# A change to a kernel

A Trainium2 kernel in Tile for eight cores. Each change is traced through the code before it is run; then its result is given, and at the end why.

## The reference

~~~python
import numpy as np
import jax
import jax.numpy as jnp
def _softmax(x, axis=-1):
    return jax.nn.softmax(x, axis=axis)
def _gelu(x):
    return jax.nn.gelu(x, approximate=True)
def _silu(x):
    return jax.nn.silu(x)
def _sigmoid(x):
    return jax.nn.sigmoid(x)
def _layernorm(x, axis=-1, eps=1e-05):
    m = jnp.mean(x, axis=axis, keepdims=True)
    v = jnp.var(x, axis=axis, keepdims=True)
    return (x - m) / jnp.sqrt(v + eps)
def _scatter_add(tgt, idx, src, axis=0):
    return tgt.at[idx].add(src)
def _segment_sum(src, seg, n):
    return jax.ops.segment_sum(src, seg, n)
kernel_name = 'mk_metaformer_d1_conv_nchw512_r2_04bee0'
def setup_float32(seed: int=0):
    np.random.seed(seed)
    _w = jnp.asarray
    def _rec_inputs():
        import jax
        import jax.numpy as jnp
        _gk = jax.random.key(0)
        x = 1.508e-05 + 1 * jax.random.normal(jax.random.fold_in(_gk, 1), (8, 256, 64, 64), jnp.float32)
        return x
    x = _rec_inputs()
    def _L0_conv_setup():
        import jax, jax.numpy as jnp
        import numpy as np
        CHANNELS = [256, 128, 64, 32]
        key = jax.random.key(0)
        x = jax.random.normal(key, (8, 256, 64, 64), dtype=jnp.float32)
        return {'x': x, 'ind': 0}
    _L0_conv_all = _L0_conv_setup()
    _L0_conv_in = {k: v for k, v in _L0_conv_all.items() if k in ()}
    del _L0_conv_all
    def _L0_ffn_setup():
        import jax, jax.numpy as jnp
        import numpy as np
        MARK_AX, OP_ADD, OP_SUB = (0, 1, 2)
        ALU_LO, ALU_HI = (16, 32)
        AX_CARRY_LO, AX_CARRY_HI = (48, 32)
        OPCODE_BASE = 40
        OUTPUT_LO, OUTPUT_HI, CARRY = (64, 72, 80)
        NIB_A, NIB_B, OP_START = (0, 1, 10)
        RESULT, CARRY_OUT = (50, 101)
        GE_POS, GE_DIM = (8, 80)
        OPC_ADD, OPC_SUB = (25, 26)
        B, S, D = (8, 2048, 256)
        def _decode_nibble(x, base):
            return jnp.argmax(x[..., base:base + 16] > 0.5, axis=-1).astype(x.dtype)
        def _pipeline(h, W, b):
            for i in range(3):
                h = jnp.einsum('bspd,od->bspo', h, W[i]) + b[i]
                if i < 2:
                    h = jax.nn.relu(h)
            return h
        key = jax.random.key(0)
        kx, k1, k2, k3, k4 = jax.random.split(key, 5)
        x_bd = jax.random.uniform(kx, (B, S, D), dtype=jnp.float32)
        Wa = jax.random.normal(k1, (3, GE_DIM, GE_DIM), dtype=jnp.float32) * 0.05
        ba = jax.random.normal(k2, (3, GE_DIM), dtype=jnp.float32) * 0.05
        Ws = jax.random.normal(k3, (3, GE_DIM, GE_DIM), dtype=jnp.float32) * 0.05
        bs = jax.random.normal(k4, (3, GE_DIM), dtype=jnp.float32) * 0.05
        return {'x_bd': x_bd, 'Wa': Wa, 'ba': ba, 'Ws': Ws, 'bs': bs}
    _L0_ffn_all = _L0_ffn_setup()
    _L0_ffn_in = {k: v for k, v in _L0_ffn_all.items() if k in ('Wa', 'ba', 'Ws', 'bs')}
    del _L0_ffn_all
    return {'x': x, 'L0_ffn_Wa': _L0_ffn_in['Wa'], 'L0_ffn_ba': _L0_ffn_in['ba'], 'L0_ffn_Ws': _L0_ffn_in['Ws'], 'L0_ffn_bs': _L0_ffn_in['bs']}
def reference_float32(x, L0_ffn_Wa, L0_ffn_ba, L0_ffn_Ws, L0_ffn_bs):
    import jax
    import jax.numpy as jnp
    def _L0_conv_ref(x, ind):
        import jax, jax.numpy as jnp
        import numpy as np
        CHANNELS = [256, 128, 64, 32]
        C = CHANNELS[ind]
        assert x.shape[1] == C
        kernel = jnp.full((C, 1, 3, 3), 1.0 / 9.0, dtype=x.dtype)
        out = jax.lax.conv_general_dilated(x, kernel, window_strides=(1, 1), padding=((1, 1), (1, 1)), feature_group_count=C, dimension_numbers=('NCHW', 'OIHW', 'NCHW'))
        return out
    def _L0_ffn_ref(x_bd, Wa, ba, Ws, bs):
        import jax, jax.numpy as jnp
        import numpy as np
        MARK_AX, OP_ADD, OP_SUB = (0, 1, 2)
        ALU_LO, ALU_HI = (16, 32)
        AX_CARRY_LO, AX_CARRY_HI = (48, 32)
        OPCODE_BASE = 40
        OUTPUT_LO, OUTPUT_HI, CARRY = (64, 72, 80)
        NIB_A, NIB_B, OP_START = (0, 1, 10)
        RESULT, CARRY_OUT = (50, 101)
        GE_POS, GE_DIM = (8, 80)
        OPC_ADD, OPC_SUB = (25, 26)
        B, S, D = (8, 2048, 256)
        def _decode_nibble(x, base):
            return jnp.argmax(x[..., base:base + 16] > 0.5, axis=-1).astype(x.dtype)
        def _pipeline(h, W, b):
            for i in range(3):
                h = jnp.einsum('bspd,od->bspo', h, W[i]) + b[i]
                if i < 2:
                    h = jax.nn.relu(h)
            return h
        x = x_bd
        Bsz, seq, _ = x.shape
        x_ge = jnp.zeros((Bsz, seq, GE_POS, GE_DIM), dtype=x.dtype)
        x_ge = x_ge.at[..., 0, NIB_A].set(_decode_nibble(x, ALU_LO))
        x_ge = x_ge.at[..., 1, NIB_A].set(_decode_nibble(x, ALU_HI))
        x_ge = x_ge.at[..., 0, NIB_B].set(_decode_nibble(x, AX_CARRY_LO))
        x_ge = x_ge.at[..., 1, NIB_B].set(_decode_nibble(x, AX_CARRY_HI))
        x_ge = x_ge.at[..., :, OP_START + OPC_ADD].set(x[..., OPCODE_BASE + OPC_ADD][..., None])
        x_ge = x_ge.at[..., :, OP_START + OPC_SUB].set(x[..., OPCODE_BASE + OPC_SUB][..., None])
        mark = x[..., MARK_AX] > 0.5
        m_add = mark & (x[..., OP_ADD] > 0.5)
        m_sub = mark & ~(x[..., OP_ADD] > 0.5) & (x[..., OP_SUB] > 0.5)
        active = (m_add | m_sub).astype(x.dtype)
        y_add = _pipeline(x_ge, Wa, ba)
        y_sub = _pipeline(x_ge, Ws, bs)
        y = jnp.where(m_add[..., None, None], y_add, jnp.where(m_sub[..., None, None], y_sub, x_ge))
        res_lo = jnp.clip(jnp.round(y[..., 0, RESULT]), 0, 15).astype(jnp.int32)
        res_hi = jnp.clip(jnp.round(y[..., 1, RESULT]), 0, 15).astype(jnp.int32)
        oh_lo = jax.nn.one_hot(res_lo, 16, dtype=x.dtype) * active[..., None]
        oh_hi = jax.nn.one_hot(res_hi, 16, dtype=x.dtype) * active[..., None]
        carry = (jnp.round(y[..., 1, CARRY_OUT]) > 0.5).astype(x.dtype) * active
        out = x
        out = out.at[..., OUTPUT_LO:OUTPUT_LO + 16].add(2.0 * oh_lo)
        out = out.at[..., OUTPUT_HI:OUTPUT_HI + 16].add(2.0 * oh_hi)
        out = out.at[..., CARRY].add(carry)
        return out
    def _gn(v, G=32, eps=1e-05):
        B_, C_, H_, W_ = v.shape
        g = v.reshape(B_, G, C_ // G, H_, W_)
        m = jnp.mean(g, axis=(2, 3, 4), keepdims=True)
        s = jnp.var(g, axis=(2, 3, 4), keepdims=True)
        return ((g - m) / jnp.sqrt(s + eps)).reshape(v.shape)
    def _ln_c(v, eps=1e-06):
        m = jnp.mean(v, axis=1, keepdims=True)
        s = jnp.var(v, axis=1, keepdims=True)
        return (v - m) / jnp.sqrt(s + eps)
    def _ln_t(v, eps=1e-05):
        m = jnp.mean(v, axis=-1, keepdims=True)
        s = jnp.var(v, axis=-1, keepdims=True)
        return (v - m) / jnp.sqrt(s + eps)
    def _to_tokens(v):
        B_, C_, H_, W_ = v.shape
        return v.reshape(B_, C_, H_ * W_).transpose(0, 2, 1)
    def _from_tokens(t, like):
        B_, C_, H_, W_ = like.shape
        return t.transpose(0, 2, 1).reshape(B_, C_, H_, W_)
    x = x + _L0_conv_ref(_ln_c(x), 0)
    t = _to_tokens(x)
    t = t + _L0_ffn_ref(_ln_t(t), L0_ffn_Wa, L0_ffn_ba, L0_ffn_Ws, L0_ffn_bs)
    x = _from_tokens(t, x)
    return x
_drawn_inputs = setup_float32
def setup_float32(seed=0):
    import zlib
    import numpy as np
    out = dict(_drawn_inputs(seed))
    spreads = {}
    factors = {}
    for name, (base, spread) in spreads.items():
        noise = np.random.default_rng([zlib.crc32(name.encode()), seed]).standard_normal(out[name].shape)
        drawn = base * np.exp(spread * noise) if base else spread * noise
        out[name] = jnp.asarray(drawn.astype(out[name].dtype))
    for name, factor in factors.items():
        out[name] = (out[name] * factor).astype(out[name].dtype)
    return out
def setup_inputs():
    return {k: jnp.asarray(v).astype(jnp.bfloat16) for k, v in setup_float32(0).items()}
def reference(**inputs):
    out = reference_float32(**{k: v.astype(jnp.float32) for k, v in inputs.items()})
    return jax.tree.map(lambda v: v.astype(jnp.bfloat16), out)
~~~

## The kernel

This version passes the check below.

~~~python
import numpy as np
import ml_dtypes
from concourse import mybir, bass
from concourse.libnrt import PhysicalAddress, get_dma_mask_from_physical, logical_to_physical_core_id
F32 = mybir.dt.float32
BF = mybir.dt.bfloat16
ACTF = mybir.ActivationFunctionType
OP = mybir.AluOpType
LOADS = [0, 2, 4, 8, 16, 32]
UNITS = [(0, 1), (1, 2)] + [(a, a + 2) for a in range(2, 32, 2)]
CHUNKS = [0, 2] + list(range(4, 33, 4))
DECODE = [(0, 8, "Pool"), (8, 16, "Pool"), (16, 24, "Pool"), (24, 32, "DVE")]
FFN_AFTER = {8: [("d", 0)], 16: [("d", 1), ("g", 0)], 18: [("g", 1), ("p", 0)], 22: [("g", 2)], 24: [("d", 2), ("g", 3), ("p", 1)],
             26: [("g", 4)], 30: [("d", 3), ("g", 5), ("p", 2), ("g", 6), ("g", 7), ("p", 3)]}
PIECES = [(0, 8), (8, 16), (16, 24), (24, 32)]
NB = 7
XN = 12
AHEAD = 0.05
EARLY = 0.5
LEAD = 21
LAT = {("PE", "PE"): 0.0, ("PE", "ACT"): 0.2, ("PE", "DVE"): 0.2, ("ACT", "ACT"): 0.03, ("Pool", "Pool"): 0.105, ("ACT", "Pool"): 0.1}
MAGIC = 12582912.0
def input_shard_spec():
    return {"x": (("core_a", "core_b", "hbm"), None, None, None)}
def _tables():
    p = np.arange(128)
    row, col = p // 64, p % 64
    near = np.abs(col[:, None] - col[None, :]) <= 1
    b_self = near
    b_prev = near & (row[:, None] == 1) & (row[None, :] == 0)
    b_next = near & (row[:, None] == 0) & (row[None, :] == 1)
    ident = np.eye(128)
    nib = np.broadcast_to((16 - np.arange(16))[None, :], (128, 16))
    idx = np.broadcast_to(np.arange(1, 17)[None, :], (128, 16))
    return np.concatenate([b_self, b_prev, b_next, ident, nib, idx], axis=1).astype(ml_dtypes.bfloat16)
def _rows():
    r = np.zeros((1, 789))
    for n in range(2):
        for pos in range(2):
            for k in range(4):
                r[0, (2 * n + pos) * 128 + 32 * k + 6 * n + 5] = 1.0
        r[0, 512 + 34 + 80 + 81 * n] = 1.0
    return r.astype(ml_dtypes.bfloat16)
class Planner:
    def __init__(self):
        self.ops = []
        self.banks = {}
    def add(self, eng, dur, deps, fn, prio, acq=None):
        engs = eng if isinstance(eng, tuple) else (eng,)
        durs = dur if isinstance(dur, tuple) else (dur,) * len(engs)
        self.ops.append(dict(e=dict(zip(engs, durs)), deps=[d for d in deps if d is not None], fn=fn, prio=prio, acq=acq))
        return len(self.ops) - 1
    def users(self, bank_op, ops):
        self.banks.setdefault(bank_op, set()).update(ops)
    def run(self):
        n = len(self.ops)
        end, where = [None] * n, [None] * n
        free = {}
        left = list(range(n))
        order = []
        slots = [0.0] * NB
        n_t = n_f = 0
        held = {}
        t_left = sum(o["acq"] == "T" for o in self.ops)
        of_bank = {}
        for b, us in self.banks.items():
            for u in us:
                of_bank.setdefault(u, []).append(b)
        waiting = {b: set(us) for b, us in self.banks.items()}
        def slot(kind, wanted):
            if not slots or (kind == "T" and wanted and n_t >= NB - 1) or (kind == "F" and t_left and n_f):
                return None
            return min(slots)
        wanted = False
        while left:
            cand = {}
            for i in left:
                o = self.ops[i]
                if any(end[d] is None for d in o["deps"]):
                    continue
                base = 0.0
                if o["acq"]:
                    wanted |= o["acq"] == "F"
                    base = slot(o["acq"], wanted)
                    if base is None:
                        continue
                for g, dur in o["e"].items():
                    r = base
                    for d in o["deps"]:
                        r = max(r, end[d] + LAT.get((where[d], g), 0.13))
                    cand.setdefault(g, []).append((max(r, free.get(g, 0.0)), o["prio"], i, dur))
            best = None
            for g, c in cand.items():
                t0 = min(c)[0]
                pick = min((q for q in c if q[0] <= t0 + (EARLY if q[1] < 25 else AHEAD)), key=lambda q: (q[1], q[0], q[2]))
                if best is None or pick[0] < best[0][0]:
                    best = (pick, g)
            (s, _, i, dur), g = best
            end[i], where[i] = s + dur, g
            if g != "DMA":
                free[g] = end[i]
            if self.ops[i]["acq"]:
                slots.remove(min(slots))
                held[i] = self.ops[i]["acq"]
                t_left -= held[i] == "T"
                n_t += held[i] == "T"
                n_f += held[i] == "F"
            for b in of_bank.get(i, ()):
                waiting[b].discard(i)
                if not waiting[b]:
                    slots.append(max(end[u] for u in self.banks[b]) + 0.15)
                    n_t -= held[b] == "T"
                    n_f -= held[b] == "F"
            order.append((s, len(order), i, g))
            left.remove(i)
        W=4.0
        for g in ("PE","ACT","DVE"):
            b={}
            for s, _, i, gg in order:
                if gg==g: b[int(s//W)]=b.get(int(s//W),0)+self.ops[i]["e"][g]
            print("PLAN",g,' '.join(f"{int(100*b.get(w,0)/W):3d}" for w in range(20)), sum(b.values()))
        for s, _, i, g in sorted(order):
            if self.ops[i]["fn"]:
                self.ops[i]["fn"](g)
        return max(end)
def kernel(tc, ins, outs):
    nc = tc.nc
    x, out = ins["x"], outs[0]
    xv = x[:, :, :, :].rearrange("b (h p) r c -> p h (b r c)", h=2)
    ov = out[:, :, :, :].rearrange("b k r c -> k b (r c)")
    weights = (ins["L0_ffn_Wa"], ins["L0_ffn_Ws"])
    biases = (ins["L0_ffn_ba"], ins["L0_ffn_bs"])
    tab_dram = nc.inline_tensor(_tables(), name="tables")
    row_dram = nc.inline_tensor(_rows(), name="rows")
    NCK = len(CHUNKS) - 1
    with tc.sbuf_pool(name="big", bufs=1) as big, tc.sbuf_pool(name="ring", bufs=3) as ring, \
            tc.psum_pool(name="ps", bufs=1) as ps:
        land = big.tile([128, 8, 8192], BF, name="land")
        landF = big.tile([128, 8, 1024], BF, name="landF")
        xs = big.tile([128, 2, 4096], BF, name="xs")
        xn = big.tile([128, 12, 256], BF, name="xn")
        tab = big.tile([128, 544], BF, name="tab")
        jc = big.tile([128, 2, 256], BF, name="jc")
        mcol = big.tile([128, 1], BF, name="mcol")
        bits = big.tile([128, 32, 64], BF, name="bits")
        s32 = big.tile([128, 32, 32], BF, name="s32")
        base = big.tile([128, 32, 6], BF, name="base")
        feat = big.tile([128, 8, 4, 32], BF, name="feat")
        m_sb = big.tile([128, 32], F32, name="m_sb")
        ssq = big.tile([128, 2, 32], F32, name="ssq")
        junk = [big.tile([128, 256], BF, name=f"junk{i}") for i in range(4)]
        pw = big.tile([80, 2, 2, 81], BF, name="pw")
        w2n = big.tile([81, 277], BF, name="w2n")
        bcol = big.tile([80, 2, 3], BF, name="bcol")
        apad = big.tile([81, 2, 2, 128], BF, name="apad")
        w1t = big.tile([128, 324], BF, name="w1t")
        wz = big.tile([128, 128], BF, name="wz")
        w1 = big.tile([128, 4, 324], BF, name="w1")
        w2 = big.tile([128, 4, 81], BF, name="w2")
        w3 = big.tile([81, 6], BF, name="w3")
        mk = big.tile([128, 2, 32], BF, name="mk")
        act = big.tile([128, 32], F32, name="act")
        ft = big.tile([128, 8, 128], BF, name="ft")
        h2s = [big.tile([81, 2, 512], BF, name=f"h2{i}") for i in range(3)]
        h1 = [big.tile([128, 3, 512], BF, name=f"h1{i}") for i in range(3)]
        bself, bprev, bnext = tab[:, 0:128], tab[:, 128:256], tab[:, 256:384]
        ident, nibw, idx16 = tab[:, 384:512], tab[:, 512:528], tab[:, 528:544]
        own = land[:, 0, :]
        banks, pair = {}, {}
        misc = ps.tile([128, 512], F32, name="misc")
        mps = misc[:, 0:32]
        yps = misc[:, 64:256].rearrange("p (t n k) -> p t n k", n=2, k=3)
        nc.vector.memset(wz[:], 0.0)
        nc.vector.memset(jc[:], -1.0 / 256)
        warm = wz[:].unsqueeze(1).to_broadcast([128, 4, 128])
        nc.vector.memset(mcol[:], 1.0 / 256)
        nc.vector.memset(apad[:], 0.0)
        nc.vector.memset(w2n[:], 0.0)
        nc.vector.memset(base[:, :, 5:6], 1.0)
        hot = ring.tile([128, 1], F32, name="hot")
        nc.scalar.activation(out=hot[:], in_=wz[:, 0:1], func=ACTF.Sqrt)
        def load(i):
            a, b = LOADS[i] * 128, LOADS[i + 1] * 128
            nc.sync.dma_start(out=xs[:, :, a:b], in_=xv[:, :, a:b])
        load(0)
        load(1)
        nc.sync.dma_start(out=tab[:], in_=tab_dram[:, :])
        for i in range(2, len(LOADS) - 2):
            load(i)
        for n in range(2):
            wv = weights[n][:, :, :].rearrange("l o d -> o l d")
            nc.sync.dma_start(out=pw[:, n, :, 0:80], in_=wv[:, 0:3:2, :])
            nc.sync.dma_start(out=w2n[0:80, 34 + 81 * n:114 + 81 * n], in_=wv[:, 1, :])
            nc.sync.dma_start(out=bcol[:, n, :], in_=biases[n][:, :].rearrange("l o -> o l"), allow_slow_non_contiguous=True)
        load(len(LOADS) - 2)
        nc.sync.dma_start(out=apad[80:81].rearrange("p n q c -> p (n q c)"), in_=row_dram[:, 0:512])
        nc.sync.dma_start(out=w2n[80:81, :], in_=row_dram[:, 512:789])
        for h, off in ((0, -160), (0, 96), (1, -32)):
            nc.gpsimd.affine_select(out=jc[:, h, :], in_=jc[:, h, :], pattern=[[1, 256]], compare_op=OP.not_equal,
                                    fill=255.0 / 256, base=off, channel_multiplier=-1)
        P = Planner()
        t_load, t = [], 2.6
        for i in range(len(LOADS) - 1):
            t += 0.2 * (LOADS[i + 1] - LOADS[i]) + (0.42 if i == 2 else 0.0)
            if i == len(LOADS) - 2:
                t_weights = P.add("DMA", t - 2.0, [], None, 0)
            t_load.append(P.add("DMA", t, [], None, 0))
        uses = [0]
        def take():
            uses[0] += 1
            return uses[0], []
        def bank(b):
            if b not in banks:
                banks[b] = ps.tile([128, 512], F32, name="T", bufs=NB)
            return banks[b][:]
        def px(t, n=1):
            v = bank(pair[t]).rearrange("p (a c) -> p a c", a=2)
            return v[:, t % 2 if t > 1 else 0, :] if n == 1 else v
        def bc(ap, n, m):
            return ap.unsqueeze(2).to_broadcast([128, n, m])
        def spans(a, b):
            m = (a // (XN) + 1) * XN
            return [(a, b)] if b <= m else [(a, m), (m, b)]
        def sl(a, b):
            return slice(a % (XN), a % (XN) + b - a)
        def warmup(_):
            for i in range(6):
                nc.tensor.matmul(misc[:], lhsT=wz[:], rhs=warm, start=True, stop=True, skip_group_check=True)
        P.add("PE", 2.5, [], warmup, -1)
        sends = []
        tin, xns, mcps, fins, convs, touts, evacs = {}, {}, {}, {}, [], [], []
        def stage_tin(a, b):
            k = take()[0]
            for t in range(a, b):
                pair[t] = k
            ld = t_load[[i for i in range(len(LOADS) - 1) if LOADS[i] <= b - 1][-1]]
            def f(_):
                for j in range(b - a):
                    c = (a + j) * 128
                    for h in range(2):
                        nc.tensor.matmul(px(a + j), lhsT=xs[:, h, c:c + 128], rhs=jc[:, h, :],
                                         start=(j == 0 and h == 0), stop=True, skip_group_check=True)
            c = P.add("PE", 0.25 * (b - a), [ld], f, 10 * a - LEAD, acq="T")
            for t in range(a, b):
                tin[t] = c
        nsq = [0]
        def square(k, t, deps, prio):
            def f(_):
                nsq[0] += 1
                nc.scalar.activation(out=junk[nsq[0] % 4][:], in_=px(t), func=ACTF.Square, accum_out=ssq[:, k, t:t + 1])
            return P.add("ACT", 0.36, deps, f, prio)
        small = {}
        def stage_a(a, b):
            n, pr = b - a, 10 * a - LEAD
            sq = [square(0, t, [tin[t]], pr) for t in range(a, b)]
            st = {}
            def fsq(_):
                st["s"] = ring.tile([128, 2, 4], F32, name="sa", bufs=6)
                nc.scalar.activation(out=st["s"][:, 0, 0:n], in_=ssq[:, 0, a:b], func=ACTF.Sqrt, scale=81.0 / 256, bias=81e-6)
            c = P.add("ACT", 0.1, sq, fsq, pr)
            c = P.add("DVE", 0.08, [c], lambda _: nc.vector.reciprocal(st["s"][:, 1, 0:n], st["s"][:, 0, 0:n]), pr)
            lo = a
            while lo < b:
                hi = min(b, lo // 2 * 2 + 2)
                prev = [convs[i] for i, (p, q) in enumerate(UNITS[:len(convs)]) if p - 1 < hi - XN and lo - XN < q + 1]
                def fx(_, lo=lo, hi=hi):
                    if hi - lo == 2:
                        nc.vector.tensor_tensor(xn[:, sl(lo, hi), :], px(lo, 2), bc(st["s"][:, 1, lo - a:hi - a], 2, 256), OP.mult)
                    else:
                        nc.vector.tensor_tensor(xn[:, lo % (XN), :], px(lo), st["s"][:, 1, lo - a:hi - a].to_broadcast([128, 256]), OP.mult)
                d = P.add("DVE", 0.07 + 0.267 * (hi - lo), [c] + prev, fx, pr)
                for t in range(lo, hi):
                    xns[t] = d
                lo = hi
        mlast = []
        def means(a, b, prio):
            ld = t_load[[i for i in range(len(LOADS) - 1) if LOADS[i] < b][-1]]
            def mm(_):
                for t in range(a, b):
                    for h in range(2):
                        nc.tensor.matmul(mps[:, t:t + 1], lhsT=xs[:, h, t * 128:t * 128 + 128], rhs=mcol[:],
                                         start=(h == 0), stop=(h == 1), skip_group_check=True)
            c = P.add("PE", 0.055 * (b - a), [ld] + mlast, mm, prio)
            mlast[:] = [P.add("DVE", 0.07, [c], lambda _: nc.vector.tensor_copy(m_sb[:, a:b], mps[:, a:b]), prio)]
            for t in range(a, b):
                mcps[t] = mlast[0]
        def slots(t0, t1):
            a, b = [q for q in PIECES if q[0] <= t0 < q[1]][0]
            v = s32[:, a:b, :].rearrange("p (i k) f -> p k i f", k=4)
            m = (b - a) // 4
            if (t0, t1) == (a, b):
                return v
            k, i = divmod(t0 - a, m)
            if t1 - t0 <= m:
                return v[:, k, i:i + t1 - t0, :]
            return v[:, k:k + (t1 - t0) // m, :, :]
        def S(t):
            return xs[:, :, t * 128:(t + 1) * 128]
        def stage_b(a, b):
            n, pr = b - a, 10 * a
            def conv(_):
                def mm(lo, hi, w, off):
                    for q0, q1 in spans(lo + off, hi + off):
                        o0 = q0 - off
                        o = px(o0, 2) if q1 - q0 == 2 else px(o0)
                        r = xn[:, sl(q0, q1), :] if q1 - q0 == 2 else xn[:, q0 % (XN), :]
                        nc.tensor.matmul(o, lhsT=w, rhs=r, start=False, stop=True, skip_group_check=True)
                mm(a, b, bself, 0)
                if max(a, 1) < b:
                    mm(max(a, 1), b, bprev, -1)
                mm(a, min(b, 31), bnext, 1)
            cvs = [P.add("PE", 0.35 * n, [xns[t] for t in range(max(a - 1, 0), min(b + 1, 32))], conv, pr)]
            convs.append(cvs[-1])
            sq = [square(1, t, cvs, pr) for t in range(a, b)]
            st = {}
            def fsq(_):
                st["s"] = ring.tile([128, 4, 2], F32, name="sb", bufs=6)
                nc.scalar.activation(out=st["s"][:, 0, 0:n], in_=ssq[:, 1, a:b], func=ACTF.Sqrt, scale=0.25 / 256, bias=0.25e-5)
            thr = P.add("ACT", 0.1, sq, fsq, pr)
            rc = P.add("DVE", 0.08, [thr], lambda _: nc.vector.reciprocal(st["s"][:, 1, 0:n], st["s"][:, 0, 0:n]), pr)
            g = P.add("DVE", 0.07, [rc], lambda _: nc.vector.tensor_scalar(st["s"][:, 2, 0:n], st["s"][:, 1, 0:n], 0.5, 1.0, OP.mult, OP.add), pr)
            def pv(lo, hi):
                return px(a, 2)[:, :, lo:hi] if n == 2 else px(a)[:, lo:hi].unsqueeze(1)
            cmp = OP.is_le if [q for q in DECODE if q[0] <= a < q[1]][0][2] == "Pool" else OP.is_gt
            bt = P.add("DVE", 0.07 + 0.067 * n, [thr], lambda _: nc.vector.tensor_tensor(
                bits[:, a:b, :], pv(160, 224), bc(st["s"][:, 0, 0:n], n, 64), cmp), pr + 2)
            uu = P.add("DVE", 0.075, [rc], lambda _: nc.vector.tensor_tensor(
                base[:, a:b, 3:5], pv(225, 227), bc(st["s"][:, 1, 0:n], n, 2), OP.mult), pr + 2)
            def fs(g_):
                for j in range(n):
                    gg, mm, t = st["s"][:, 2, j:j + 1], m_sb[:, a + j:a + j + 1], px(a + j).rearrange("p (h c) -> p h c", h=2)
                    if g_ == "ACT":
                        nc.scalar.activation(out=S(a + j), in_=t, func=ACTF.Identity, scale=gg, bias=mm)
                    else:
                        nc.vector.scalar_tensor_tensor(S(a + j), t, gg, mm.unsqueeze(2).to_broadcast([128, 2, 128]), OP.mult, OP.add)
            ss = [P.add(("DVE", "ACT") if a >= 4 else "DVE", (0.40 * n, 0.45 * n) if a >= 4 else 0.4 * n,
                        [g, mcps[a], mcps[b - 1], bt, uu], fs, pr)]
            fins[(a, b)] = [bt, uu] + ss
            view = lambda: bank(pair[a]).bitcast(BF)[:, 0:512].rearrange("p (h c) -> p h c", h=2)
            def tout(_):
                O = view()
                for j in range(n):
                    for h in range(2):
                        nc.tensor.transpose(O[:, h, j * 128:(j + 1) * 128], S(a + j)[:, h, :], ident)
            to = P.add("PE", 0.11 * n, ss, tout, pr)
            touts.append(to)
            c0, c1 = [c for c in zip(CHUNKS, CHUNKS[1:]) if c[0] <= a < c[1]][0]
            o0 = (a - c0) * 128
            evacs.append(P.add(("DVE", "ACT"), (0.07 + 0.134 * n, 0.05 + 0.213 * n), [to], lambda g: copy(
                g, own[:, c0 * 256:c1 * 256].rearrange("p (h c) -> p h c", h=2)[:, :, o0:o0 + n * 128], view()[:, :, 0:n * 128]), pr))
            P.users(tin[a], evacs[-1:])
            if b == c1:
                kc = CHUNKS.index(c0)
                P.add("Pool", 0.3, evacs[-1:], lambda _: sends[0](kc), -1)
        def weight_prep(prio):
            res = []
            wk = misc[:, 64:388]
            cols = lambda n, pos, f: apad[0:80, n, pos, 6 * n + f::32]
            wide = lambda v: v.to_broadcast([80, 4])
            w = []
            clear = P.add("Pool", 1.1, [], lambda _: nc.gpsimd.memset(w1[:], 0.0), 30)
            def pool(dur, f, d=(t_weights,)):
                w.append(P.add("Pool", dur, list(d), lambda _: f(), prio))
                return w[-1]
            for n in range(2):
                p0 = pw[:, n, 0, :]
                pool(0.13, lambda n=n, p0=p0: nc.gpsimd.tensor_copy(cols(n, 0, 0), wide(p0[:, 0:1])))
                pool(0.13, lambda n=n, p0=p0: nc.gpsimd.tensor_copy(cols(n, 0, 2), wide(p0[:, 1:2])))
                pool(0.15, lambda n=n, p0=p0: nc.gpsimd.tensor_tensor(cols(n, 1, 1), wide(p0[:, 0:1]), wide(p0[:, 1:2]), OP.add))
                for pos in range(2):
                    pool(0.18, lambda n=n, p0=p0, pos=pos: nc.gpsimd.tensor_scalar(
                        apad[0:80, n, pos, :].rearrange("p (k c) -> p k c", k=4)[:, :, 6 * n + 3:6 * n + 5],
                        p0[:, 35:37].unsqueeze(1).to_broadcast([80, 4, 2]), 0.5, None, OP.mult))
                pool(0.13, lambda n=n: nc.gpsimd.tensor_copy(apad[0:80, n, :, 6 * n + 5::32], bcol[:, n, 0:1].unsqueeze(1).to_broadcast([80, 2, 4])))
            pool(0.13, lambda: nc.gpsimd.tensor_copy(w2n[0:80, 114:196:81], bcol[:, :, 1]))
            pool(0.13, lambda: nc.gpsimd.tensor_copy(pw[:, :, 1, 80], bcol[:, :, 2]))
            def step(mm, dur, ev, evd):
                c = P.add("PE", dur, w + mlast, lambda _: mm(), prio)
                c = P.add(("DVE", "ACT"), evd, [c], ev, prio)
                mlast[:] = [c]
                res.append(c)
            def mm1():
                for pos in range(2):
                    for n in range(2):
                        c = (2 * pos + n) * 81
                        nc.tensor.matmul(wk[:, c:c + 81], lhsT=apad[:, n, pos, :], rhs=ident[0:81, 0:81], start=True, stop=True, skip_group_check=True)
            step(mm1, 0.2, lambda g: copy(g, w1t[:], wk), (0.41, 0.32))
            for k in range(4):
                res.append(pool(0.42, lambda k=k: nc.gpsimd.tensor_copy(w1[32 * k:32 * k + 32, k, :], w1t[32 * k:32 * k + 32, :]), (mlast[0], clear)))
            def tr():
                for i, (lo, hi) in enumerate(((34, 162), (162, 277), (0, 115), (115, 196))):
                    nc.tensor.matmul(wk[0:hi - lo, 81 * i:81 * i + 81], lhsT=w2n[:, lo:hi], rhs=ident[0:81, 0:81],
                                     start=True, stop=True, skip_group_check=True)
            def ev(g):
                for lo, hi, rows in ((0, 1, 128), (1, 3, 115), (3, 4, 81)):
                    copy(g, w2[0:rows, lo:hi, :], wk[0:rows, 81 * lo:81 * hi].rearrange("p (i c) -> p i c", c=81))
            step(tr, 0.2, ev, (0.55, 0.5))
            def tr3():
                for n in range(2):
                    nc.tensor.matmul(wk[0:81, 80 * n:80 * n + 80], lhsT=pw[:, n, 1, :], rhs=ident[0:80, 0:80],
                                     start=True, stop=True, skip_group_check=True)
            def ev3(g):
                v = wk[0:81, 0:160].rearrange("p (n c) -> p n c", n=2)
                copy(g, w3[:, 0:2], v[:, :, 50])
                copy(g, w3[:, 2:6].rearrange("p (n c) -> p n c", n=2), v[:, :, 50:80:29])
            step(tr3, 0.1, ev3, (0.15, 0.15))
            return res
        def copy(g, o, i):
            if g == "ACT":
                nc.scalar.activation(out=o, in_=i, func=ACTF.Copy)
            else:
                nc.vector.tensor_copy(o, i)
        def decode(a, b, eng, deps, prio):
            return (decode_pool if eng == "Pool" else decode_dve)(a, b, deps, prio)
        def to_feat(a, b, fs, prio):
            bb = take()[0]
            i0, i1 = a // 4, b // 4
            pt = lambda: bank(bb).bitcast(BF)[:, 0:128 * (i1 - i0)].rearrange("p (i c) -> p i c", c=128)
            def tr(_):
                for i in range(i0, i1):
                    nc.tensor.transpose(pt()[:, i - i0, :], feat[:, i, :, :].rearrange("p k f -> p (k f)"), ident)
            c0_ = c = P.add("PE", 0.06 * (i1 - i0), fs, tr, prio, acq="F")
            c = P.add(("ACT", "DVE"), (0.05 + (i1 - i0) * 0.107, 0.07 + (i1 - i0) * 0.134), [c], lambda g: copy(g, ft[:, i0:i1, :], pt()), prio)
            P.users(c0_, [c])
            return c
        def decode_pool(a, b, deps, prio):
            n = b - a
            cell = {}
            def op(cols, f, d):
                return P.add("Pool", 0.14 + 0.0022 * n * cols, d, lambda _: f(), prio)
            tt = nc.gpsimd.tensor_tensor
            V, Z = (lambda lo, hi, st=1: cell["v"][:, 0:n, lo:hi:st]), (lambda lo, hi, st=1: cell["z"][:, 0:n, lo:hi:st])
            def f0():
                cell["v"] = ring.tile([128, 8, 45], BF, name="pv", bufs=1)
                cell["z"] = ring.tile([128, 8, 45], BF, name="pz", bufs=1)
                cell["t"] = ring.tile([128, 8, 12], BF, name="pt", bufs=1)
                tt(Z(0, 24), bits[:, a:b, 16:64:2], bits[:, a:b, 17:64:2], OP.mult)
            z = op(24, f0, deps + prev_decode[:1])
            v = op(24, lambda: tt(V(0, 24), bits[:, a:b, 16:64:2], Z(0, 24), OP.add), [z])
            lo, m = 0, 24
            while m > 3:
                hi, h = lo + m, m // 2
                t = op(h, lambda lo=lo, hi=hi, h=h: tt(cell["t"][:, 0:n, 0:h], Z(lo, hi, 2), V(lo + 1, hi, 2), OP.mult), [z, v])
                z = op(h, lambda lo=lo, hi=hi, h=h: tt(Z(hi, hi + h), Z(lo, hi, 2), Z(lo + 1, hi, 2), OP.mult), [z])
                v = op(h, lambda lo=lo, hi=hi, h=h: tt(V(hi, hi + h), V(lo, hi, 2), cell["t"][:, 0:n, 0:h], OP.add), [t])
                lo, m = hi, h
            z = op(3, lambda: nc.gpsimd.tensor_scalar(cell["t"][:, 0:n, 0:3], Z(42, 45), -1.0, 1.0, OP.mult, OP.add), [z])
            def fp():
                cell["p"] = ring.tile([128, 8, 4], BF, name="pp", bufs=1)
                nc.gpsimd.tensor_scalar(cell["p"][:, 0:n, 0:3], bits[:, a:b, 0:3], -1.0, 1.0, OP.mult, OP.add)
            p = op(3, fp, deps)
            e0 = op(1, lambda: tt(mk[:, 0, a:b], cell["p"][:, 0:n, 0], cell["p"][:, 0:n, 1], OP.mult), [p])
            e1 = op(1, lambda: tt(cell["p"][:, 0:n, 3], cell["p"][:, 0:n, 0], cell["p"][:, 0:n, 2], OP.mult), [p])
            c = op(3, lambda: tt(base[:, a:b, 0:3], V(42, 45), cell["t"][:, 0:n, 0:3], OP.mult), [z, v])
            e1 = op(1, lambda: tt(mk[:, 1, a:b], cell["p"][:, 0:n, 3], bits[:, a:b, 1], OP.mult), [e1])
            op(1, lambda: tt(act[:, a:b], mk[:, 0, a:b], mk[:, 1, a:b], OP.add), [e0, e1])
            ff = feat[:].rearrange("p i k f -> p (i k) f")
            fs = [op(6, lambda m=m: tt(ff[:, a:b, 6 * m:6 * m + 6], base[:, a:b, :], mk[:, m, a:b].unsqueeze(2).to_broadcast([128, n, 6]), OP.mult),
                     [c, e0, e1]) for m in range(2)]
            return to_feat(a, b, fs, prio)
        def decode_dve(a, b, deps, prio):
            n = b - a
            cell = {}
            def chain(dur, f, d):
                return P.add("DVE", dur, d, lambda _: f(), prio)
            def f0():
                cell["q"] = ring.tile([128, 8, 3, 16], BF, name="qt", bufs=1)
                nc.vector.tensor_tensor(cell["q"][:, 0:n], bits[:, a:b, 16:64].rearrange("p t (k i) -> p t k i", k=3),
                                        nibw.unsqueeze(1).unsqueeze(1).to_broadcast([128, n, 3, 16]), OP.mult)
            c = chain(0.07 + n * 48 / 1920, f0, deps + prev_decode)
            for w in (8, 4, 2, 1):
                def fm(w=w):
                    q = cell["q"][:, 0:n]
                    nc.vector.tensor_tensor(q[:, :, :, 0:w], q[:, :, :, 0:w], q[:, :, :, w:2 * w], OP.max)
                c = chain(0.07 + n * 3 * w / 1920, fm, [c])
            def fz():
                cell["z"] = ring.tile([128, 8, 3], BF, name="z", bufs=1)
                nc.vector.tensor_scalar(cell["z"][:, 0:n], cell["q"][:, 0:n, :, 0], 0.0, 16.0, OP.is_gt, OP.mult)
            c = chain(0.08, fz, [c])
            c = chain(0.1, lambda: nc.vector.tensor_tensor(base[:, a:b, 0:3], cell["z"][:, 0:n], cell["q"][:, 0:n, :, 0], OP.subtract), [c])
            e0 = chain(0.08, lambda: nc.vector.tensor_tensor(mk[:, 0, a:b], bits[:, a:b, 0], bits[:, a:b, 1], OP.mult), deps)
            def f2():
                cell["m"] = ring.tile([128, 8], BF, name="ms0", bufs=1)
                nc.vector.tensor_tensor(cell["m"][:, 0:n], bits[:, a:b, 0], bits[:, a:b, 2], OP.mult)
            e1 = chain(0.08, f2, deps + prev_decode)
            e1 = chain(0.08, lambda: nc.vector.scalar_tensor_tensor(mk[:, 1, a:b], bits[:, a:b, 1], 0.5, cell["m"][:, 0:n], OP.is_lt, OP.mult), [e1])
            chain(0.08, lambda: nc.vector.tensor_tensor(act[:, a:b], mk[:, 0, a:b], mk[:, 1, a:b], OP.add), [e0, e1])
            ff = feat[:].rearrange("p i k f -> p (i k) f")
            fs = []
            for m in range(2):
                fs.append(chain(0.17, lambda m=m: nc.vector.tensor_tensor(
                    ff[:, a:b, 6 * m:6 * m + 6], base[:, a:b, :], mk[:, m, a:b].unsqueeze(2).to_broadcast([128, n, 6]), OP.mult), [c, e0, e1]))
            return to_feat(a, b, fs, prio)
        def relu(g, o, i):
            if g == "ACT":
                nc.scalar.activation(out=o, in_=i, func=ACTF.Relu)
            else:
                nc.vector.tensor_scalar(o, i, 0.0, None, OP.max)
        yops, l2s, done = {}, {}, {}
        EV, EVT = ("ACT", "DVE"), (0.48, 0.6)
        def group(i, deps, prio):
            hb = h1[i % 3]
            h2 = h2s[i % 3]
            h1s, l3 = [], []
            for j, (lo, hi) in enumerate(((0, 128), (128, 243), (243, 324))):
                b, d = take()
                def l1(_, b=b, lo=lo, hi=hi):
                    for k in range(4):
                        nc.tensor.matmul(bank(b)[0:hi - lo, k * 128:(k + 1) * 128], lhsT=w1[:, k, lo:hi], rhs=ft[:, i, :],
                                         start=True, stop=True, skip_group_check=True)
                c0_ = c = P.add("PE", 0.24, deps, l1, prio, acq="F")
                c = P.add(EV, EVT, [c] + l2s.get(i - 3, []), lambda g, b=b, j=j, r=hi - lo: relu(g, hb[0:r, j, :], bank(b)[0:r, :]), prio)
                P.users(c0_, [c])
                h1s.append(c)
            for pos in range(2):
                b, d = take()
                rows = ((0, 0, 128), (1, 1, 115)) if pos == 0 else ((2, 1, 115), (3, 2, 81))
                def l2(_, b=b, rows=rows):
                    for q, (wi, hi, r) in enumerate(rows):
                        nc.tensor.matmul(bank(b)[0:81, :], lhsT=w2[0:r, wi, :], rhs=hb[0:r, hi, :], start=(q == 0), stop=(q == 1), skip_group_check=True)
                c0_ = c = P.add("PE", 0.45, [h1s[hi] for _, hi, _ in rows], l2, prio, acq="F")
                l2s.setdefault(i, []).append(c)
                c = P.add(EV, EVT, [c] + yops.get(i - 3, []), lambda g, b=b, pos=pos: relu(g, h2[:, pos, :], bank(b)[0:81, :]), prio)
                P.users(c0_, [c])
                def l3f(_, pos=pos):
                    for k in range(4):
                        o = yps[:, 4 * i + k, :, 0] if pos == 0 else yps[:, 4 * i + k, :, 1:3]
                        nc.tensor.matmul(o, lhsT=h2[:, pos, k * 128:(k + 1) * 128], rhs=w3[:, 0:2] if pos == 0 else w3[:, 2:6],
                                         start=True, stop=True, skip_group_check=True)
                l3.append(P.add("PE", 0.15, [c], l3f, prio))
            yops[i] = l3
        def post(pi, prio):
            a, b = PIECES[pi]
            n = b - a
            deps = [d for i in range(a // 4, b // 4) for d in yops[i]]
            st = {}
            def ch(dur, f, d):
                return P.add("DVE", dur, d, lambda _: f(), prio)
            def f0():
                st["y0"] = ring.tile([128, 8, 3], F32, name="y0", bufs=2)
                st["y1"] = ring.tile([128, 8, 3], F32, name="y1", bufs=2)
                st["e"] = ring.tile([128, 8, 2], BF, name="e", bufs=2)
                st["c"] = ring.tile([128, 8], BF, name="c", bufs=2)
                st["eq"] = ring.tile([128, 2, 8, 16], BF, name="eq", bufs=2)
                nc.vector.tensor_tensor(st["y0"][:, 0:n], yps[:, a:b, 0, :], mk[:, 0, a:b].unsqueeze(2).to_broadcast([128, n, 3]), OP.mult)
            c0 = ch(0.12, f0, deps + done.get(pi - 2, []))
            gat = [d for u, f in fins.items() if a <= u[0] < b for d in f]
            def fgat():
                nc.gpsimd.tensor_copy(slots(a, b), xs[:, 1, a * 128:b * 128].rearrange("p (k i c) -> p k i c", k=4, c=128)[:, :, :, 96:128])
            gt = P.add("Pool", 0.1 + n * 32 / 1000, gat, lambda _: fgat(), prio)
            c1 = ch(0.12, lambda: nc.vector.tensor_tensor(st["y1"][:, 0:n], yps[:, a:b, 1, :], mk[:, 1, a:b].unsqueeze(2).to_broadcast([128, n, 3]), OP.mult), [c0])
            c = ch(0.12, lambda: nc.vector.tensor_tensor(st["y0"][:, 0:n], st["y0"][:, 0:n], st["y1"][:, 0:n], OP.add), [c0, c1])
            cc_ = ch(0.1, lambda: nc.vector.scalar_tensor_tensor(st["c"][:, 0:n], st["y0"][:, 0:n, 2], 0.5, act[:, a:b], OP.is_gt, OP.mult), [c])
            cc_ = ch(0.1, lambda: nc.vector.tensor_tensor(slots(a, b)[:, :, :, 16], slots(a, b)[:, :, :, 16], st["c"][:, 0:n].rearrange("p (k i) -> p k i", k=4), OP.add), [cc_, gt])
            y = lambda: st["y1"][:, 0:n, 0:2]
            c = ch(0.1, lambda: nc.vector.tensor_scalar(y(), st["y0"][:, 0:n, 0:2], 0.0, 15.0, OP.max, OP.min), [c])
            c = ch(0.1, lambda: nc.vector.tensor_scalar(y(), y(), MAGIC, MAGIC - 1.0, OP.add, OP.subtract), [c])
            c = ch(0.1, lambda: nc.vector.tensor_tensor(st["e"][:, 0:n], y(), act[:, a:b].unsqueeze(2).to_broadcast([128, n, 2]), OP.mult), [c])
            last = [cc_]
            q = ch(0.07 + n * 32 / 960, lambda: nc.vector.tensor_tensor(
                st["eq"][:, :, 0:n], st["e"][:, 0:n, :].rearrange("p t w -> p w t").unsqueeze(3).to_broadcast([128, 2, n, 16]),
                idx16.unsqueeze(1).unsqueeze(1).to_broadcast([128, 2, n, 16]), OP.is_equal), [c])
            q = ch(0.07 + n * 32 / 3840, lambda: nc.vector.tensor_scalar(st["eq"][:, :, 0:n], st["eq"][:, :, 0:n], 2.0, None, OP.mult), [q])
            for w in range(2):
                def fs(w=w):
                    d = slots(a, b)[:, :, :, 8 * w:8 * w + 16]
                    nc.vector.tensor_tensor(d, d, st["eq"][:, w, 0:n].rearrange("p (k i) f -> p k i f", k=4), OP.add)
                last = [ch(0.07 + n * 16 / 960, fs, [q] + last)]
            done[pi] = last
            m = n // 4
            bb, d = take()
            pt = lambda: bank(bb).bitcast(BF)[:, 0:128 * m].rearrange("p (i c) -> p i c", c=128)
            def tr(_):
                for i in range(m):
                    nc.tensor.transpose(pt()[:, i, :], s32[:, a + 4 * i:a + 4 * i + 4, :].rearrange("p k f -> p (k f)"), ident)
            c0_ = c = P.add("PE", 0.06 * m, last, tr, prio, acq="F")
            o = landF[:, 0, a * 32:b * 32].rearrange("p (i c) -> p i c", i=m)
            c = P.add(("ACT", "DVE"), (0.05 + 0.107 * m, 0.07 + 0.134 * m), [c], lambda g: copy(g, o, pt()), prio)
            P.users(c0_, [c])
            P.add("Pool", 0.3, [c], lambda _: sends[0](NCK + pi), -1)
        prev_decode = [P.add("Pool", 0.9, [], lambda _: nc.gpsimd.memset(feat[:], 0.0), 30)]
        nexta = 0
        wp, fd = [], {}
        def ffn(what, prio):
            kind, i = what
            if kind == "d":
                a, b, eng = DECODE[i]
                deps = [d for u, f in fins.items() if a <= u[0] < b for d in f]
                c = decode(a, b, eng, deps, prio)
                prev_decode[:] = [c]
                for j in range(a // 4, b // 4):
                    fd[j] = c
            elif kind == "g":
                group(i, [fd[i]] + wp, prio)
            else:
                post(i, prio)
        for a, b in ((0, 4), (4, 8), (8, 16), (16, 32)):
            means(a, b, 5 * a + 12)
        wp = weight_prep(175)
        for a, b in UNITS:
            while nexta < len(UNITS) and (nexta == 0 or UNITS[nexta - 1][1] < min(b + 1, 32)):
                p, q = UNITS[nexta]
                stage_tin(p, q)
                stage_a(p, q)
                nexta += 1
            stage_b(a, b)
            for k, what in enumerate(FFN_AFTER.get(a, ())):
                ffn(what, (10 * a + 25 if what[0] == "d" else (900 if what[0] == "p" else 1000) + 10 * a + 20 + 10 * k))
        def store(lo, hi, a, b):
            src = land[:, lo:hi, a * 256:b * 256].rearrange("p b (h c) -> p h b c", h=2)
            for ch0, p0, p1, h in ((96, 0, 128, 0), (224, 0, 32, 1), (0, 32, 96, 1)):
                nc.sync.dma_start(out=ov[ch0:ch0 + p1 - p0, lo:hi, a * 128:b * 128], in_=src[p0:p1, h])
        def store_f(lo, hi, a, b):
            w = (b - a) * 32
            for k in range(4):
                px = a * 128 + k * w
                nc.sync.dma_start(out=ov[64:96, lo:hi, px:px + w], in_=landF[32 * k:32 * k + 32, lo:hi, a * 32:b * 32])
        NP = len(PIECES)
        def send(k):
            for arm in tc.SwitchCoreId([mybir.EngineType.Pool], n=256):
                r = arm.logical % 8
                if r == 0:
                    if k == 0:
                        cc.wait_entry_barrier(synchronizes=[land[:, 1:8, :], landF[:, 1:8, :]])
                    continue
                dst = PhysicalAddress.from_phys(logical_to_physical_core_id(arm.logical - r, arm.node_id_4, trn_type="TRN2"), node_id=arm.node_id_4)
                t, a, b = (land, CHUNKS[k] * 256, CHUNKS[k + 1] * 256) if k < NCK else (landF, PIECES[k - NCK][0] * 32, PIECES[k - NCK][1] * 32)
                cc.remote_dma(t[:, r, a:b], t[:, 0, a:b], remote_sem=cc.sems[k], pid=dst.pnc, routing_id=dst.rid,
                              dma_engine_mask=get_dma_mask_from_physical(arm.pa.phys, dst.phys))
        sends.append(send)
        with tc.collective(replica_groups=[list(range(8))], shared_outs=[land[:, 1:8, :], landF[:, 1:8, :]], sems=NCK + NP) as cc:
            with tc.manual_schedule(engines={mybir.EngineType.PE, mybir.EngineType.Activation, mybir.EngineType.DVE, mybir.EngineType.Pool}):
                P.run()
            for arm in tc.SwitchCoreId([mybir.EngineType.Pool, mybir.EngineType.SP], n=256):
                r = arm.logical % 8
                base_id = arm.logical - r
                dst = PhysicalAddress.from_phys(logical_to_physical_core_id(base_id, arm.node_id_4, trn_type="TRN2"), node_id=arm.node_id_4)
                if r == 0:
                    n = sum(get_dma_mask_from_physical(logical_to_physical_core_id(base_id + s, arm.node_id_4, trn_type="TRN2"), dst.phys).bit_count()
                            for s in range(1, 8))
                    for k in range(NCK):
                        cc.wait_inc(cc.sems[k], n, acquire=[land[:, 1:8, CHUNKS[k] * 256:CHUNKS[k + 1] * 256]])
                    for k, (a, b) in enumerate(PIECES):
                        cc.wait_inc(cc.sems[NCK + k], n, acquire=[landF[:, 1:8, a * 32:b * 32]])
                    store(0, 1, CHUNKS[0], CHUNKS[1])
                    store(1, 8, CHUNKS[0], CHUNKS[1])
                    for k in range(1, NCK):
                        store(0, 8, CHUNKS[k], CHUNKS[k + 1])
                    for a, b in PIECES:
                        store_f(0, 8, a, b)
~~~

## The check

Each version is built for the chip and then run in the instruction-level simulator with its race detector on. The run must end, and the outputs must be finite and agree with the reference within bounds. A version can fail by a data race, a semaphore race, a deadlock, NaN or inf, wrong values, a read of memory that it has not written, or a refusal by the build. The simulator fills memory that was never written with NaN and refuses most reads of bytes that still belong to an earlier tile. Tile gives a tile its slot at its first write; tiles of one tag take their slots in the order in which the code first writes them, while other ready work may be reordered; a deadlock over slots is found when the kernel is built.

## Change 1, to the kernel above

~~~diff
--- before.py
+++ after.py
@@ -33,6 +33,14 @@
     nib = np.broadcast_to((16 - np.arange(16))[None, :], (128, 16))
     idx = np.broadcast_to(np.arange(1, 17)[None, :], (128, 16))
     return np.concatenate([b_self, b_prev, b_next, ident, nib, idx], axis=1).astype(ml_dtypes.bfloat16)
+def _center():
+    c = np.arange(256)
+    j = np.full((128, 2, 256), -1.0 / 256)
+    for h in range(2):
+        ch = (c + 160) % 256 - 128 * h
+        ok = (ch >= 0) & (ch < 128)
+        j[ch[ok], h, c[ok]] = 255.0 / 256
+    return j.reshape(128, 512).astype(ml_dtypes.bfloat16)
 def _rows():
     r = np.zeros((1, 789))
     for n in range(2):
@@ -131,6 +139,7 @@
     weights = (ins["L0_ffn_Wa"], ins["L0_ffn_Ws"])
     biases = (ins["L0_ffn_ba"], ins["L0_ffn_bs"])
     tab_dram = nc.inline_tensor(_tables(), name="tables")
+    jc_dram = nc.inline_tensor(_center(), name="center")
     row_dram = nc.inline_tensor(_rows(), name="rows")
     NCK = len(CHUNKS) - 1
     with tc.sbuf_pool(name="big", bufs=1) as big, tc.sbuf_pool(name="ring", bufs=3) as ring, \
@@ -171,7 +180,6 @@
         mps = misc[:, 0:32]
         yps = misc[:, 64:256].rearrange("p (t n k) -> p t n k", n=2, k=3)
         nc.vector.memset(wz[:], 0.0)
-        nc.vector.memset(jc[:], -1.0 / 256)
         warm = wz[:].unsqueeze(1).to_broadcast([128, 4, 128])
         nc.vector.memset(mcol[:], 1.0 / 256)
         nc.vector.memset(apad[:], 0.0)
@@ -182,6 +190,7 @@
         def load(i):
             a, b = LOADS[i] * 128, LOADS[i + 1] * 128
             nc.sync.dma_start(out=xs[:, :, a:b], in_=xv[:, :, a:b])
+        nc.sync.dma_start(out=jc[:], in_=jc_dram[:, :].rearrange("p (h c) -> p h c", h=2))
         load(0)
         load(1)
         nc.sync.dma_start(out=tab[:], in_=tab_dram[:, :])
@@ -195,11 +204,8 @@
         load(len(LOADS) - 2)
         nc.sync.dma_start(out=apad[80:81].rearrange("p n q c -> p (n q c)"), in_=row_dram[:, 0:512])
         nc.sync.dma_start(out=w2n[80:81, :], in_=row_dram[:, 512:789])
-        for h, off in ((0, -160), (0, 96), (1, -32)):
-            nc.gpsimd.affine_select(out=jc[:, h, :], in_=jc[:, h, :], pattern=[[1, 256]], compare_op=OP.not_equal,
-                                    fill=255.0 / 256, base=off, channel_multiplier=-1)
         P = Planner()
-        t_load, t = [], 2.6
+        t_load, t = [], 2.65
         for i in range(len(LOADS) - 1):
             t += 0.2 * (LOADS[i + 1] - LOADS[i]) + (0.42 if i == 2 else 0.0)
             if i == len(LOADS) - 2:
~~~

### Trace

1. The diff in order.
- `_center()` is new. It builds a host array `[128, 2, 256]` filled with -1/256, sets 255/256 at chosen entries, and returns it as `[128, 512]` bf16.
- `jc_dram = nc.inline_tensor(_center(), name="center")` is a new DRAM constant.
- The VectorE `memset` of `jc` is removed.
- A new `nc.sync.dma_start(out=jc[:], ...)` sits before `load(0)`, and its source is viewed as `p h c`.
- The three GpSimd `affine_select` calls on `jc` are removed.
- `t_load, t = [], 2.65` replaces 2.6, which only feeds the planner's model.
- No PSUM bank, semaphore or pool tag is named anywhere in the diff.

2. Is the new DMA legal, and does it fill all of `jc`? `jc` is `[128, 2, 256]` BF, that is 128 partitions by 1024 bytes. The source is `[128, 512]` bf16, and `rearrange("p (h c) -> p h c", h=2)` gives `[128, 2, 256]`. The shapes agree and the dtypes match, so no cast is needed on the sync queue; the Trainium skill's DMA page reserves casts for GpSimd. Dim 0 is the partition and the last dim is contiguous. Every element of `jc` is written, and no extra SBUF is taken. Both -1/256 and 255/256 are exact in bf16, since 255 needs eight significant bits.

3. Who reads `jc`, and is the read ordered after the DMA? The only reader is `stage_tin`: `nc.tensor.matmul(px(a + j), lhsT=xs[:, h, c:c + 128], rhs=jc[:, h, :], ...)`. The write is traced before `P.run()` emits any matmul, so the read-after-write dependency on tile `jc` is recorded and Tile emits its semaphore. `xs` and `tab` are loaded through the same kind of tracked tile write. Issue order on the sync queue is not relied on. The removed memset and selects had no explicit waits attached, and `jc` has no other writer left.

4. Do the neighbours of the removed blocks lose anything? On VectorE, the memset of `wz` is now followed by the memset of `mcol`; these are separate tiles. On GpSimd, the preamble selects vanish, so the first Pool work is planned work such as the memsets of `feat` and `w1`, neither of which touches `jc`.

5. Does 2.65 change correctness? Each `t_load` entry has engine "DMA" and `fn` None, so it emits nothing. The number moves planned start times by 0.05, which can alter the order of emitted operations. The planner still refuses a candidate whose `deps` are not ended (`if any(end[d] is None ...)`) and still bounds bank use through `slots`, so data order and bank accounting hold on the modelled plan. Whether the exact new order meets any slot trouble cannot be enumerated by hand, but the printed slot rules give no sign of it.

6. Does `_center()` hold the same matrix as the removed code? The old selects keep an entry where `base + c - p` is not 0 and fill 255/256 where it is 0.
- (h=0, off=-160): c = p + 160, for p = 0..95, giving c = 160..255.
- (h=0, off=96): c = p - 96, for p = 96..127, giving c = 0..31.
- (h=1, off=-32): c = p + 32, for p = 0..127, giving c = 32..159.

With channel ch = p + 128h (from `x.rearrange("b (h p) r c -> p h (b r c)", h=2)`), the old rule is c = (ch + 160) % 256, or equivalently ch = (c - 160) % 256 = (c + 96) % 256.

7. The new rule is `ch = (c + 160) % 256 - 128 * h`, with entries placed at `j[ch[ok], h, c[ok]]`. So column c takes full channel (c + 160) % 256. By hand:
- c = 0: old channel 96, new channel 160 (p=32, h=1).
- c = 32: old channel 128, new channel 192.
- c = 160: old channel 0, new channel 320 % 256 = 64.
- c = 255: old channel 95, new channel 415 % 256 = 159.

The two differ by 64 at every column. The forward map ch to c was written where its inverse was needed; 160 is not its own negative modulo 256, as 128 would be.

8. Do the consumers expect the old layout or the new one? `bits[:, a:b, :]` comes from `pv(160, 224)`, and the decode uses `bits[..., 0]` as the mark, 1 as the add flag, 2 as the sub flag and 16:64 as the three nibbles. The reference has these at channels 0, 1, 2 and 16..63. The old layout puts channel 0 at column 160, which fits; the new one puts channel 64 there. `pv(225, 227)` is meant to be channels 65 and 66; it now yields channels 129 and 130.

9. Do the stores follow the shift? `store` uses `(96, 0, 128, 0)`, so column 0 goes to output channel 96; `(224, 0, 32, 1)`, so column 128 goes to channel 224; and `(0, 32, 96, 1)`, so column 160 goes to channel 0. `store_f` writes columns 224..255 to channels 64..95. All of these keep the old map and the diff touches none of them. Output channel 96 therefore receives the data of input channel 160.

10. Could the error be masked? `S(a + j)` is written from the PSUM tile `px` as scale times value plus `m_sb`, so the residual x itself comes through `jc` in permuted order and nothing restores the original channel. The per-pixel sums of squares and the means do not depend on channel order, so the square roots and reciprocals stay well defined and finite. The FFN one-hot additions also depend on wrong flags.

11. Weighing. The DMA, its ordering, its space and its legality all close. The matrix is rotated by 64 channels, on every schedule, for every pixel and every core. The outputs should be finite and unrelated to the reference channel by channel, since the input is independent normal noise per channel. A planner reordering fault is only remotely possible and ranks well below. The forecast is wrong values.

Verdict before the run: it gives wrong values (chance of passing: 2 in 100).

### Result

The version gave wrong values.

~~~text
AssertionError: relative error 1.416011e+00 > 2e-2
assert 1.4160112949225987 < 0.02
~~~

## Trying a fix

Step 7 found this fault: `ch = (c + 160) % 256 - 128 * h` uses the forward map from channel to column where the inverse is needed. The relative error of 1.416011 against 2e-2 is about the square root of 2, as unrelated channels of equal variance give. The repair must supply (c + 96) % 256.

~~~diff
--- before.py
+++ after.py
@@ -38,5 +38,5 @@
     j = np.full((128, 2, 256), -1.0 / 256)
     for h in range(2):
-        ch = (c + 160) % 256 - 128 * h
+        ch = (c + 96) % 256 - 128 * h
         ok = (ch >= 0) & (ch < 128)
         j[ch[ok], h, c[ok]] = 255.0 / 256
~~~

With 96 the table puts channel 0 at column 160, channel 96 at column 0 and channel 128 at column 32, exactly what the three removed selects filled and what the decode and the stores expect. The patch alters only constant values, so shapes, order and space stay as in a run that already ended without a race. A second numerical fault hidden by the rotation is possible but unlikely, since both constants are exact in bf16. Chance of passing: 96 in 100.

The patched version passed the check.

The run confirms that one changed constant cures the fault: the outputs agree within bounds, with no race or deadlock reported in the simulator; the patched version was not run on a chip. Nothing is over-ordered and nothing of the change is given up, since the DMA of `jc`, the removed memset and selects and the 2.65 all stay. The printed `pv`, `store` and `store_f` lines need no mending.

## Why change 1 failed

The rule comes from the code's arithmetic: a table indexed by column has to name the channel that the readers of that column expect, so it needs the inverse of the channel-to-column map. Before the change, each `affine_select` stated the relation itself, base + c - p = 0, and no inverse had to be written. A chip would compute the same permuted outputs, so harm is not confined to the checker.

The trace in hindsight. The forecast before the first run was right. Step 7 decided it, by evaluating both maps at columns 0, 32, 160 and 255; recounted, its values hold. Step 8's channels 129 and 130 for columns 225 and 226 also hold, as do the three ranges of step 6. The result settles that the new DMA of `jc` builds and that the run reaches the comparison, as steps 2 and 3 expected. Step 5 left the planner's new order unenumerated and rested on the printed slot rules; the run ended without a deadlock, and the patched version, which passed, also keeps 2.65.

To carry over. When an on-chip index fill such as `affine_select` is replaced by a host table, evaluate the old and new maps at a few columns, and check whether the table needs the forward map or its inverse.
